# A change to a kernel

A Trainium2 kernel in raw Bass. Each change is traced through the code before it is run; then its result is given, and at the end why.

## The inputs

From the reference program:

~~~python
kernel_name = 'mk_hybrid_d1_jaxref_r8_09f96b'
~~~

The reference program's inputs, by name, type and shape:

~~~text
L0_attn_a_x: float32 [4, 256, 256]
L0_attn_a_w_dq: float32 [192, 256]
L0_attn_a_w_uq: float32 [256, 192]
L0_attn_a_w_dkv: float32 [64, 256]
L0_attn_a_w_uk: float32 [256, 64]
L0_attn_a_w_uv: float32 [256, 64]
L0_attn_a_w_qr: float32 [1024, 192]
L0_attn_a_w_kr: float32 [1024, 256]
L0_attn_a_w_out: float32 [256, 256]
L0_attn_b_Wq: float32 [256, 256]
L0_attn_b_Wk: float32 [256, 64]
L0_attn_b_Wv: float32 [256, 64]
L0_attn_b_Wo: float32 [256, 256]
L0_ffn_router_w: float32 [8, 256]
L0_ffn_Wg: float32 [8, 688, 256]
L0_ffn_Wu: float32 [8, 688, 256]
L0_ffn_Wd: float32 [8, 256, 688]
~~~

## The kernel

This version passes the check below. Parts that the changes do not touch are left out, as marked.

~~~python
import math
from contextlib import ExitStack
import numpy as np
import concourse.bass as bass
from concourse import mybir
F32 = mybir.dt.float32
BF16 = mybir.dt.bfloat16
U16 = mybir.dt.uint16
I32 = mybir.dt.int32
U32 = mybir.dt.uint32
ALU = mybir.AluOpType
ACT = mybir.ActivationFunctionType
AX = mybir.AxisListType.X
P = 128
B, S, D = 4, 256, 256
T = B * S
NT = T // P
KD = D // P
EPS = 1e-5
HA, HDA, RD, CQ, CKV = 16, 16, 64, 192, 64
# ... lines 21 to 24 left out
CQH = CQ // 2
RA = 96
PARTS = 3
# ... lines 28 to 30 left out
E, I, TOPK = 8, 688, 2
IH = I // 2
GU = 2 * I
CH = [115, 115, 115, 115, 114, 114]
CO = [0, 115, 230, 345, 460, 574]
ROUTED = T * TOPK
SLOTS_T = (ROUTED - E) // P + E
SLOTS = SLOTS_T * P
def shape_constants():
    def bf16(x):
        return (np.ascontiguousarray(x, dtype=np.float32).view(np.uint32) >> 16).astype(np.uint16)
# ... lines 42 to 52 left out
    masks = np.stack([np.concatenate([none, diag], 1), np.concatenate([diag.T, none], 1)], 1)
    sel = np.arange(PARTS * 32)[:, None] % 32 == np.arange(32)[None, :]
    tri = q[:, None] < q[None, :]
    e = np.arange(E, dtype=np.float32)
    small = np.concatenate([
        e,
        np.repeat(e[:, None], E, 1).T.reshape(-1) * P,
        (e[None, :] < e[:, None]).astype(np.float32).reshape(-1),
        np.arange(24, dtype=np.float32),
    ]).astype(np.float32)
# ... lines 63 to 69 stand in the diff
        def sb(name, shape, dt):
            return ctx.enter_context(nc.sbuf_tensor(name, shape, dt))
        def sem(name):
            return ctx.enter_context(nc.semaphore(name))
        wgu = sb("wgu", [P, E * KD * GU], F32)
        R1 = sb("R1", [P, E * 6 * D], F32)
        R2 = sb("R2", [P, 6144], F32)
        xres = sb("xres", [P, NT, D], F32)
        XN = sb("XN", [P, NT * D], F32)
        xnT = sb("xnT", [P, KD, T], F32)
# ... lines 80 to 85 left out
        ident = sb("ident_sb", [P, P], F32)
# ... lines 87 to 89 left out
        xn = XN[:, :].rearrange("p (t d) -> p t d", t=NT)
# ... lines 91 to 121 left out
        nmax = XN[:, 1536:1600].rearrange("p (q h) -> p q h", q=2)
        nrem = XN[:, 1600:1664].rearrange("p (q h) -> p q h", q=2)
        rec = XN[:, 1664:1672].rearrange("p (q j) -> p q j", q=2)
        nparts = XN[:, 1672:1768].bitcast(BF16).rearrange("p (q n h) -> p q n h", q=2, n=PARTS)
# ... lines 126 to 128 left out
        bst = stat[:, 0:NT * 6].rearrange("p (t n) -> p t n", t=NT)
        mv = stat[:, 48:48 + NT * 2].rearrange("p (t n) -> p t n", t=NT)
        var = stat[:, 64:72]
        std = stat[:, 72:80]
        rstd = stat[:, 80:88]
        slot = stat[:, 88:104].bitcast(I32)
        w01 = sb("w01", [P, 2, NT], F32)
# ... lines 136 to 141 left out
        yo = R2[:, o:o + 512].rearrange("p (n d) -> p n d", n=2); o += 512
        rw = R2[:, o:o + KD * E].rearrange("p (k e) -> p k e", k=KD); o += KD * E
# ... lines 144 to 151 left out
        ntl = R2[:, o:o + E]; o += E
        base = R2[:, o:o + E]; o += E
        posb = R2[:, o:o + 64].rearrange("p (t e) -> p t e", t=NT); o += 64
        slf = R2[:, o:o + 16]; o += 16
        ecm = R2[0:1, o:o + 24 * 7].rearrange("p (i e) -> p i e", e=7); o += 168
        eidf = R2[0:1, o:o + 24]; o += 24
        eid = R2[0:1, o:o + 24].bitcast(I32); o += 24
        dlt = R2[:, o:o + NT]; o += NT
        ex1 = R2[:, o:o + NT]; o += NT
        den = R2[:, o:o + NT]; o += NT
# ... lines 162 to 167 stand in the diff
        qsb = [st[0:RBZ, 0:HB * S // 2].bitcast(BF16).rearrange("p (h s) -> p h s", h=HB) for st in heads_b]
        ksb = [st[0:RBZ, HB * S // 2:].bitcast(BF16).rearrange("p (h s) -> p h s", h=KVB) for st in heads_b]
        vall = R2[:, 5120:5120 + NT * 64].rearrange("p (t n) -> p t n", t=NT)
        rtb = PTR[:, 0:2048].rearrange("p (m c a s) -> p m c a s", m=2, c=2, a=2)
        rsb = PTR[:, 2048:3072].rearrange("p (m a s) -> p m a s", m=2, a=2)
        rem = XN[:, 0:512].rearrange("p (a s) -> p a s", a=2)
        qparts = XN[:, 512:2048].bitcast(BF16).rearrange("p (m n a s) -> p m n a s", m=2, n=PARTS, a=2)
# ... lines 175 to 250 stand in the diff
            return (GB, (lambda h: qsb[b % 2][:, h, :]), (lambda h: ksb[b % 2][:, h // 4, :]), (lambda h: h // 4), HDB,
                    SCALE_B, wob)
# ... lines 253 to 255 left out
        def banks(l, g, shifted):
            first = 3 * (g % 2) if l == 0 else 0 if shifted else 3
            return BK[first:first + 3]
        def scores_tensor(l, b, g):
            s = AT[l]
            G, q, k, v, hd, scale, wo = heads(l, b)
            bank = banks(l, g, False)
            if g == 0 and l == 0:
                if b == 0:
                    nc.tensor.wait_ge(PA["evac_v"], 2 * len(BY_V))
                    nc.tensor.wait_ge(PA["evac_s"], 2 * len(BY_S))
                nc.tensor.wait_ge(PA["placed_k"], b * PLACED_K + PLACED_K)
                nc.tensor.wait_ge(s["placed"], b * PLACED_A + PLACED_A)
            if g == 0 and l == 2:
                if b == 0:
                    nc.tensor.wait_ge(PB["vall"], 1)
                    nc.tensor.wait_ge(PB["prod"], B + 1)
                nc.tensor.wait_ge(s["placed"], b * PLACED_B + PLACED_B)
            if g == G // 2 and l == 2:
                nc.tensor.wait_ge(PB["placed_2"], b * PLACED_B + PLACED_B)
            def free(i):
                if l == 2:
                    later(nc.tensor, s["maxima"], max(3 * (b * G + g - 1) + i + 1, 0))
                    if i == 2 and g == 0:
                        later(nc.tensor, s["max_e"], b)
                elif i == 0 and g >= 2:
                    nc.tensor.wait_ge(s["maxima"], b * 3 * G + 3 * (g - 1))
# ... lines 283 to 303 left out
            nc.tensor.wait_ge(s["lo"], b + 1)
# ... lines 305 to 315 left out
                nc.tensor.wait_ge(s["max_e"], b + 1)
            def free(i):
                if l == 2:
                    later(nc.tensor, s["exps"], max(3 * (b * G + g - 1) + i + 1, 0))
                elif i == 0 and g < 2:
                    nc.tensor.wait_ge(s["maxima"], (b + 1) * 3 * G)
                elif i == 0:
                    nc.tensor.wait_ge(s["exps"], b * 3 * G + 3 * (g - 1))
# ... lines 324 to 350 left out
            nc.tensor.wait_ge(s["exps"], b * 3 * G + 3 * (g + 1))
            later(nc.tensor, s["pv_e"], b * G + g)
            if g == (2 if l else 0):
                later(nc.tensor, s["added"], b)
            if g == 0 and l == 0:
                nc.tensor.wait_ge(PA["evac_s"], (b + 1) * len(BY_S))
            elif g == 0:
                nc.tensor.wait_ge(s["values"], b + 1)
# ... lines 359 to 370 left out
            nc.tensor.wait_ge(s["pv_e"], b * G + g + 1)
# ... lines 372 to 377 left out
        def all_t_tensor(l, b):
            s = AT[l]
            G = heads(l)[0]
            nc.tensor.wait_ge(s["divided"], b * G + G)
            for kk in range(KD):
                for t in range(2):
                    last = nc.tensor.transpose(BK[7][:, (2 * kk + t) * P:(2 * kk + t + 1) * P],
                                               otok[:, t, kk * P:(kk + 1) * P], ident[:, :])
            last.then_inc(s["all_t"], 1)
        def project_tensor(l, b):
            s = AT[l]
            G, wo = heads(l)[0], heads(l)[6]
            nc.tensor.wait_ge(s["all_e"], b + 1)
            if l == 2 and b < B - 1:
                nc.tensor.wait_ge(s["pv_e"], (b + 1) * G + 2)
            for t in range(2):
                for kk in range(KD):
                    last = nc.tensor.matmul(BK[6][:, t * D:(t + 1) * D], oT[:, kk, t * P:(t + 1) * P], wo[:, kk, :],
                                            start=kk == 0, stop=kk == KD - 1)
            last.then_inc(s["projected"], 1)
        def add_vector(l, b):
# ... lines 399 to 401 left out
            nc.vector.tensor_tensor(xb, xb, BK[6][:, :].rearrange("p (q d) -> p q d", q=2), ALU.add).then_inc(s["added"], 1)
        def maxima_vector(l, b, g):
            s = AT[l]
            G = heads(l)[0]
            bank = banks(l, g, False)
            nc.vector.wait_ge(s["scores"], b * 3 * G + 3 * g + 1)
            nc.vector.tensor_reduce(nmax[:, 0, 4 * g:4 * g + 4], bank[0][:, :].rearrange("p (n s) -> p n s", n=4),
                                    AX, ALU.max, negate=True).then_inc(s["maxima"], 1)
            for i in range(2):
                nc.vector.wait_ge(s["scores"], b * 3 * G + 3 * g + 2 + i)
                nc.vector.tensor_reduce(nmax[:, 1, 4 * g + 2 * i:4 * g + 2 * i + 2],
                                        bank[1 + i][:, :].rearrange("p (n s) -> p n s", n=2),
                                        AX, ALU.max, negate=True).then_inc(s["maxima"], 1)
        def parts_vector(l, b):
            s = AT[l]
            G = heads(l)[0]
# ... lines 418 to 429 stand in the diff
            n = b * heads(l)[0] + g
            nc.vector.wait_ge(s["pv"], n + 1)
            later(nc.vector, s["out_t"], max(n - 1, 0))
            nc.vector.tensor_copy(oun[:, g % 2, :], BK[6][:, 0:S]).then_inc(s["pv_e"], 1)
        def divide_vector(l, b, g):
            s = AT[l]
# ... lines 436 to 443 stand in the diff
                                    tt[:, :, :, 0:hd], rec[:, :, :, None].broadcast_to([P, 2, 4, hd]),
                                    ALU.mult).then_inc(s["divided"], 1)
        def max_scalar(l, b):
            s = AT[l]
            nc.scalar.wait_ge(s["max_t"], b + 1)
            nc.scalar.activation(nTs[b % 2][:, :], BK[5 if l else 7][0:PARTS * 32, :].bitcast(BF16)[:, 0:S],
                                 ACT.Copy).then_inc(s["max_e"], 1)
        def exps_scalar(l, b, g):
            s = AT[l]
            G, scale = heads(l)[0], heads(l)[5]
            n = b * G + g
            for i in range(3):
                nc.scalar.wait_ge(s["shifted"], 3 * n + i + 1)
                if i == 0:
                    later(nc.scalar, s["pv"], max(n - 1, 0))
                nc.scalar.activation(PT[:, g % 2, i, :], banks(l, g, True)[i][:, :], ACT.Exp, scale=scale).then_inc(s["exps"], 1)
        def out_scalar(l, b):
            s = AT[l]
            nc.scalar.wait_ge(s["all_t"], b + 1)
            nc.scalar.activation(oT[:, :, :], BK[7][:, :].rearrange("p (k s) -> p k s", k=KD), ACT.Copy).then_inc(s["all_e"], 1)
        def attend_a_tensor(b):
            max_tensor(0, b)
            nc.tensor.wait_ge(AT[0]["max_e"], b + 1)
            if 0 < b < B - 1:
                nc.tensor.wait_ge(PA["evac_v"], (b + 2) * len(BY_V))
                nc.tensor.wait_ge(PA["evac_s"], (b + 2) * len(BY_S))
# ... lines 470 to 521 left out
        def attend_b_vector():
# ... lines 523 to 525 left out
            for n in range(RUN + 3):
                b, g = n // GB, n % GB
                ahead = scores_in(n)
# ... lines 529 to 558 left out
        def wait_item(eng, b, i):
            if i in BY_V:
                eng.wait_ge(PA["evac_v"], b * len(BY_V) + BY_V.index(i) + 1)
# ... lines 562 to 567 stand in the diff
                if i >= 6:
                    wait_item(nc.tensor, b, i - 6)
                elif b == 1:
                    wait_item(nc.tensor, 0, i + 6 if i else 12)
                elif b > 1 and i == 0:
                    nc.tensor.wait_ge(AT[0]["maxima"], b * 3 * GA)
                if i == 0:
                    ops = [(bk[0:CQH, m * S:(m + 1) * S], wdq[:, kk, m * CQH:(m + 1) * CQH], xb[kk], kk)
                           for m in range(2) for kk in range(KD)]
                elif i == 1:
                    ops = [(bk[0:CKV, 0:S], wdkv[:, kk, :], xb[kk], kk) for kk in range(KD)]
                elif i < 6:
                    ops = [(bk[:, a * S:(a + 1) * S], wkr[:, kk, ((i - 2) * 2 + a) * P:((i - 2) * 2 + a + 1) * P], xb[kk], kk)
                           for a in range(2) for kk in range(KD)]
                elif i == 6:
                    ops = [(bk[:, m * S:(m + 1) * S], wuq[:, kk, m * P:(m + 1) * P], cqT[:, kk, :], kk)
                           for m in range(2) for kk in range(2)]
                elif i == 7:
                    wait_item(nc.tensor, b, 1)
                    ops = [(bk[:, m * S:(m + 1) * S], wuk[:, m * P:(m + 1) * P], ckvT[:, :], None) for m in range(2)]
                elif i == 8:
                    ops = [(bk[:, m * D:(m + 1) * D], ckvT[:, m * P:(m + 1) * P], wuv[:, :], None) for m in range(2)]
                else:
                    ops = [(bk[:, a * S:(a + 1) * S], wqr[:, kk, ((i - 9) * 2 + a) * P:((i - 9) * 2 + a + 1) * P], cqT[:, kk, :], kk)
                           for a in range(2) for kk in range(2)]
                for dst, w, r, kk in ops:
                    last = nc.tensor.matmul(dst, w, r, start=kk in (0, None), stop=kk in (1, None))
# ... lines 595 to 600 left out
                    nc.vector.tensor_copy(ckvT[:, :], bk[0:CKV, 0:S]).then_inc(PA["evac_v"], 1)
# ... lines 602 to 634 left out
                nc.gpsimd.tensor_tensor(dst[:, 1, :], t[:, 0, 1, :], t[:, 1, 0, :], ALU.add).then_inc(PA["summed"], 1)
# ... lines 636 to 651 left out
        def project_b_tensor():
            s = PB
            for i in range(B + 1):
                bk = BK[i % 2]
                if i >= 2:
                    nc.tensor.wait_ge(s["prod"], i - 1)
                for a in range(2):
                    if i >= 1:
                        for kk in range(KD):
                            last = nc.tensor.matmul(bk[:, a * S:(a + 1) * S], wqb[:, kk, a * P:(a + 1) * P],
                                                    xnT[:, kk, (i - 1) * S:i * S], start=kk == 0, stop=kk == KD - 1)
                    else:
                        for b in range(B):
                            for kk in range(KD):
                                last = nc.tensor.matmul(bk[32 * b:32 * b + 32, a * S:(a + 1) * S],
# ... lines 667 to 669 left out
                last.then_inc(s["item"], 1)
            for t in range(NT):
                for kk in range(KD):
                    last = nc.tensor.matmul(BK[2][:, t * 64:(t + 1) * 64], xnT[:, kk, t * P:(t + 1) * P],
                                            wkvb[:, kk, 64:128], start=kk == 0, stop=kk == KD - 1)
            last.then_inc(s["item"], 1)
        def project_b_vector():
            s = PB
            def split(i):
                hi, mid, lo = (qparts[:, i % 2, n, :, :] for n in range(PARTS))
                rs = rsb[:, i % 2, :, :]
                nc.vector.wait_ge(s["summed"], i + 1)
                if i == 2:
# ... lines 683 to 694 stand in the diff
                table = rope if i >= 1 else ropek
                nc.vector.wait_ge(s["item"], i + 1)
                if i >= 2:
                    nc.vector.wait_ge(s["summed"], i - 1)
                nc.vector.tensor_tensor(rtb[:, i % 2, 0, :, :], bk, table[:, 0, None, :].broadcast_to([P, 2, S]), ALU.mult)
                nc.vector.tensor_tensor(rtb[:, i % 2, 1, :, :], bk, table[:, 1, None, :].broadcast_to([P, 2, S]),
                                        ALU.mult).then_inc(s["prod"], 1)
# ... lines 702 to 704 left out
            nc.vector.wait_ge(s["stored0"], 16 * 2)
            nc.vector.wait_ge(s["stored1"], 16 * 2)
        def project_b_gpsimd():
            s = PB
            for i in range(B + 1):
                m = i % 2
                nc.gpsimd.wait_ge(s["prod"], i + 1)
                if i >= 2:
                    nc.gpsimd.wait_ge(s["lo"], i - 1)
                nc.gpsimd.tensor_tensor(rsb[:, m, 0, :], rtb[:, m, 0, 0, :], rtb[:, m, 1, 1, :], ALU.subtract)
                nc.gpsimd.tensor_tensor(rsb[:, m, 1, :], rtb[:, m, 0, 1, :], rtb[:, m, 1, 0, :], ALU.add).then_inc(s["summed"], 1)
            nc.gpsimd.wait_ge(s["summed"], B + 1)
            nc.gpsimd.memset(heads_b[1][64:RBZ, :], 0.0).then_inc(s["zeroed"], 1)
# ... lines 718 to 727 left out
        def store_b_scalar():
            for i in range(B + 1):
                nc.scalar.wait_ge(PB["lo"], i + 1)
                for b in range(B) if i == 0 else [i - 1]:
                    if i == 0:
                        dst, src, stored = k_d[b], qparts[32 * b:32 * b + 32, 0, :, :, :], PB["stored_k"]
                    else:
                        dst, src, stored = q_d[b], qparts[:, i % 2, :, :, :], PB[f"stored{i % 2}"]
                    nc.scalar.dma_start(dst.rearrange("(m i) h s -> (i h) m s", i=HDB // 2),
                                        src.rearrange("p n a s -> p (n a) s")).then_inc(stored, 16)
        def place_b_sync(b):
# ... lines 739 to 746 left out
            for half in range(2):
                if b >= 2:
                    nc.sync.wait_ge(AT[2]["shifted"], (b - 2) * 3 * GB + (half + 1) * 3 * GB // 2)
# ... lines 750 to 757 left out
        def route_tensor(l):
            s = FF[l]
            for t in range(NT):
                for kk in range(KD):
                    last = nc.tensor.matmul(BK[7][:, t * E:(t + 1) * E], xnT[:, kk, t * P:(t + 1) * P], rw[:, kk, :],
                                            start=kk == 0, stop=kk == KD - 1)
            last.then_inc(s["logits"], 1)
            nc.tensor.wait_ge(s["count"], 1)
            for t in range(NT + 1):
                for u in range(t + 1) if t < NT else range(NT):
                    if t < NT:
                        lhsT = tri if u == t else onesb
                        stop = u == t
                    else:
                        lhsT, stop = onesb, u == NT - 1
# ... lines 773 to 788 stand in the diff
            v.tensor_tensor(dlt, mx[:, :, 1], mx[:, :, 0], ALU.subtract).then_inc(s["dlt"], 1)
            link(*[v.max_index(mi[:, t, :], mx[:, t, :], lg[:, t, :]) for t in range(NT)])
            link(v.tensor_copy(idf, mi[:, :, 0:2].rearrange("p t k -> p k t")))
            link(*[v.tensor_tensor(oh[:, k, :, :], small[:, None, 0:E].broadcast_to([P, NT, E]),
                                   idf[:, k, :, None].broadcast_to([P, NT, E]), ALU.is_equal) for k in range(TOPK)])
            v.tensor_tensor(cnt.rearrange("p (t e) -> p t e", t=NT), oh[:, 0, :, :], oh[:, 1, :, :], ALU.add).then_inc(s["count"], 1)
            v.wait_ge(s["exp1"], 1)
            link(v.tensor_scalar_add(den, ex1, 1.0))
            link(v.reciprocal(w01[:, 0, :], den))
            link(v.tensor_tensor(w01[:, 1, :], ex1, w01[:, 0, :], ALU.mult))
            v.wait_ge(s["rank1"], 1)
# ... lines 800 to 810 left out
            v.tensor_copy(slot, slf).then_inc(s["slot"], 1)
            link(v.tensor_tensor(ecm, small[0:1, 136:160, None].broadcast_to([1, 24, 7]),
                                 base[0:1, None, 1:E].broadcast_to([1, 24, 7]), ALU.is_ge))
            link(v.tensor_reduce(eidf, ecm, AX, ALU.add))
            v.tensor_copy(eid, eidf).then_inc(s["eid"], 1)
        def route_scalar(l):
            s = FF[l]
            nc.scalar.wait_ge(s["dlt"], 1)
            nc.scalar.activation(ex1, dlt, ACT.Exp).then_inc(s["exp1"], 1)
# ... lines 820 to 825 stand in the diff
            for t in range(NT):
                for k in range(TOPK):
# ... lines 828 to 845 stand in the diff
            later(nc.tensor, s["x_e"], i)
            for kk in range(KD):
                last = nc.tensor.transpose(BK[6][:, kk * P:(kk + 1) * P], xs[:, p, kk * P:(kk + 1) * P], ident[:, :])
            last.then_inc(s["x_t"], 1)
        def expert_of(i):
            return nc.tensor.value_load(eid[0:1, bass.ds(i, 1)], min_val=0, max_val=E - 1)
        def tile_up(l, i, n, p, e):
            s = FF[l]
            nc.tensor.wait_ge(s["x_e"], i + 1)
            for half in range(2):
                later(nc.tensor, s["hid"], 2 * i)
                for gu in range(2):
                    for kk in range(KD):
                        last = nc.tensor.matmul(BK[2 * half + gu][:, 0:IH], xsT[:, p, kk, :],
                                                wgu[:, bass.ds(e * (KD * GU) + (kk * GU + gu * I + half * IH), IH)],
                                                start=kk == 0, stop=kk == KD - 1)
                    last.then_inc(s["gu"], 1)
        def tile_hidden(l, i, n, p):
# ... lines 864 to 867 left out
            for c in range(6):
                last = nc.tensor.transpose(BK[4 + c // 4][0:CH[c], (c % 4) * P:(c % 4 + 1) * P],
# ... lines 870 to 872 left out
        def tile_down(l, i, n, p, e):
# ... lines 874 to 876 left out
            later(nc.tensor, s["y_e"], i)
            for c in range(6):
                last = nc.tensor.matmul(BK[7][:, 0:D], hT[0:CH[c], p, c, :],
# ... lines 880 to 940 left out
        def experts_scalar(l):
# ... lines 942 to 957 left out
            tile_scalar_2(l, SLOTS_T - 1, (SLOTS_T - 1) // 2, 0)
            tile_scalar_y(l, SLOTS_T - 1, (SLOTS_T - 1) // 2, 0)
        def experts_vector(l):
            tile_vector(l, 0, 0, 0)
            with nc.vector.Fori(0, (SLOTS_T - 1) // 2) as r:
                tile_vector(l, 2 * r + 1, r, 1)
                tile_vector(l, 2 * r + 2, r + 1, 0)
        def experts_sync(l):
            s = FF[l]
# ... lines 967 to 1010 stand in the diff
        @block.sync
# ... lines 1012 to 1018 stand in the diff
            for dst, src in ((wdq, "wdq"), (wdkv, "wdkv"), (wkr, "wkr"), (wuq, "wuq"), (wuk, "wuk"), (wuv, "wuv"),
                             (wqr, "wqr"), (woa, "woa")):
                sp.dma_start(dst, dr[src]).then_inc(s_wa, 16)
            sp.wait_ge(s_wa, 16 * 8)
            for e in range(3):
                load_gate_up(e)
            for dst, src in ((wqb[:, :, :], "wqb"), (wkvb[:, :, :], "wkvb"), (wob[:, :, :], "wob")):
                sp.dma_start(dst, dr[src].rearrange("(k p) n -> p k n", p=P)).then_inc(s_wb, 16)
            sp.wait_ge(s_init, INIT)
            for b in range(B):
                place_a_sync(b)
            sp.wait_ge(AT[0]["shifted"], (B - 1) * 3 * GA)
            sp.wait_ge(PA["placed_k"], B * PLACED_K)
            sp.wait_ge(AT[0]["placed"], B * PLACED_A)
            wdv = R1[:, :].rearrange("p (e m) -> p e m", e=E)
            for e in range(E):
                sp.dma_start(wdv[0:CH[0], e, 0:4 * D], dr["wd4"][e]).then_inc(s_wd, 16)
                sp.dma_start(wdv[0:CH[5], e, 4 * D:6 * D], dr["wd2"][e]).then_inc(s_wd, 16)
            sp.wait_ge(AT[0]["pv"], (B - 1) * GA)
            for e in range(3, E):
                if e == 5:
                    sp.wait_ge(AT[0]["shifted"], B * 3 * GA)
# ... lines 1041 to 1046 stand in the diff
            sp.dma_start(ropek, dr["rope_k"]).then_inc(s_const, 16)
            place_b_sync(0)
            for b in range(1, B):
                place_b_sync(b)
            sp.wait_ge(AT[2]["shifted"], (B - 1) * 3 * GB)
            for e in range(6, E):
# ... lines 1053 to 1062 stand in the diff
            pool.memset(PTR[:, :], 0.0).then_inc(s_init, 1)
            pool.memset(vaug[:, :], 1.0).then_inc(s_init, 1)
            pool.memset(vaug2, 1.0).then_inc(s_init, 1)
            pool.memset(R1[0:32, 0:2 * HA * S], 0.0).then_inc(s_init, 1)
            pool.memset(room(ODD, 2 * HA * S)[0:32, :], 0.0).then_inc(s_init, 1)
            pool.wait_ge(s_init, INIT)
# ... lines 1069 to 1086 stand in the diff
            project_a_vector(1)
            for b in range(B):
                maxima_a_vector(b)
                if 0 < b < B - 1:
# ... lines 1091 to 1110 stand in the diff
            act.wait_ge(s_init, INIT)
            project_a_scalar(0)
            project_a_scalar(1)
# ... lines 1114 to 1128 left out
            norm_scalar(3)
            route_scalar(3)
            experts_scalar(3)
# ... lines 1132 to 1139 stand in the diff
            for b in range(B):
                for g in range(GA):
# ... lines 1142 to 1145 left out
                if 0 < b < B - 1:
                    project_a_tensor(b + 1)
# ... lines 1148 to 1166 stand in the diff
    import concourse.bacc as bacc
    from concourse.bass_utils import run_bass_kernel_spmd
    a = {n: np.asarray(v) for n, v in inputs.items()}
# ... lines 1170 to 1173 left out
    def chunked(w, k):
        return w.T.reshape(k, -1, w.shape[0]).transpose(1, 0, 2)
    def even_odd(w, h):
        return w.reshape(D, h, HDB // 2, 2).transpose(0, 3, 2, 1).reshape(D, -1)
    down = a["L0_ffn_Wd"].transpose(0, 2, 1)
# ... lines 1179 to 1194 left out
    dr = {n: nc.dram_tensor(f"in_{n}", v.shape, mybir.dt.from_np(v.dtype), kind="ExternalInput").ap()
# ... lines 1196 to 1200 left out
~~~

## The check

Each version is built for the chip and then run in the instruction-level simulator with its race detector on. The run must end, and the outputs must be finite and agree with the reference within bounds. A version can fail by a data race, a semaphore race, a deadlock, NaN or inf, wrong values, a read of memory that it has not written, or a refusal by the build. The simulator fills memory that was never written with NaN and refuses most reads of bytes that still belong to an earlier tile. The race detector takes semaphore waits and drains, with what follows from them, as order. Queue order serves between TensorE's matmuls and transposes, except in the row-tile case below; on another engine it does not order a compute instruction's write after an earlier compute instruction's read, whatever the distance. It also counts as data races, when nothing orders them, two engines on one PSUM bank and 32-partition quadrant, reads included; two matmuls from different row tiles of one tiling mode into one bank and quadrant; and two Pool instructions in which different Q7 cores both read or both write the same 16 partitions, the cores being counted from each operand's start partition. A wait on an engine's compute instruction covers its earlier compute instructions. Most reads of SBUF or PSUM bytes last written under another tensor's name are refused, padding included.

## Change 1, to the kernel above

~~~diff
--- before.py
+++ after.py
@@ -63,7 +63,9 @@
     small = np.broadcast_to(small, (P, small.size)).copy()
     return {"rope_a": rope_a, "rope_b": rope_b, "rope_k": rope_k, "masks": bf16(masks), "sel": bf16(sel), "tri": bf16(tri),
             "ident": np.eye(P, dtype=np.float32), "identb": bf16(np.eye(P)),
-            "onesb": bf16(np.ones((P, P))), "small": small}
+            "onesb": bf16(np.ones((P, P))), "small": small,
+            "ids": (np.arange(TOPK * NT)[None, :] * P + q[:, None]).astype(np.int32),
+            "unused": (TOPK * T + np.arange(SLOTS)[:, None]).astype(np.int32)}
 def build_hybrid(nc, dr, out):
     ctx = ExitStack()
     with ctx:
@@ -162,6 +164,8 @@
         tri = R2[:, o:o + 64].bitcast(BF16); o += 64
         onesb = R2[:, o:o + 64].bitcast(BF16); o += 64
         small = R2[:, o:o + 160]; o += 160
+        ids = R2[:, o:o + 16].bitcast(I32); o += 16
+        rows = R2[:, o:o + 2].bitcast(I32); o += 2
         assert o <= 6144, o
         yg = PTR[:, 0:2048].rearrange("p (n k d) -> p n k d", n=4, k=2)
         heads_b = [room(6 * KD * GU, (HB + KVB) * S // 2), R2[:, 0:(HB + KVB) * S // 2]]
@@ -175,76 +179,89 @@
         ropek = R2[:, 5632:6144].rearrange("p (c s) -> p c s", c=2)
         BK = [ctx.enter_context(nc.psum_tensor(f"bank{i}", [P, 512], F32)) for i in range(8)]
         xs_d = nc.dram_tensor("slots_in", [SLOTS, D], F32, kind="Internal").ap()
-        ys_d = nc.dram_tensor("slots_out", [SLOTS, D], F32, kind="Internal").ap()
+        y_d = nc.dram_tensor("rows_out", [TOPK * T + SLOTS, D], F32, kind="Internal").ap()
+        rows_d = {l: nc.dram_tensor(f"row_of_slot{l}", [SLOTS, 1], I32, kind="Internal").ap() for l in (1, 3)}
         q_d = nc.dram_tensor("q_parts", [B, PARTS * HDB, HB, S], BF16, kind="Internal").ap()
         k_d = nc.dram_tensor("k_parts", [B, PARTS * HDB, KVB, S], BF16, kind="Internal").ap()
         s_const = sem("s_const")
-        s_x = sem("s_x")
+        s_x = [sem(f"s_x{b}") for b in range(B)]
         s_wa = sem("s_wa")
         s_wb = sem("s_wb")
         s_wgu = sem("s_wgu")
         s_wd = sem("s_wd")
+        s_rows = sem("s_rows")
         s_zero = sem("s_zero")
         s_init = sem("s_init")
         s_out = sem("s_out")
+        s_own = sem("s_own")
         def named(prefix, names):
             return {n: sem(f"{prefix}_{n}") for n in names.split()}
-        LN = [named(f"ln{l}", "own vareps root normed transposed evac_s evac_v") for l in range(4)]
-        AN = ("placed values scores maxima hi rest mid lo max_t max_e shifted exps pv pv_e out_t recips "
+        LN = [named(f"ln{l}", "vareps root normed transposed evac") for l in range(4)]
+        AN = ("placed values scores maxima lo max_t max_e shifted exps pv pv_e out_t "
               "divided all_t all_e projected added")
         AT = {0: named("at0", AN), 2: named("at2", AN)}
         PA = named("pa", "item evac_s evac_v summed placed_k")
-        PB = named("pb", "placed_2 item prod summed hi rest mid lo stored_k stored0 stored1 zeroed vall")
-        FN = ("own consts logits count rank1 "
+        PB = named("pb", "placed_2 item prod summed lo stored_k stored0 stored1 zeroed vall")
+        FN = ("consts logits count rank1 "
               "slot eid dlt exp1 scatter xs0 xs1 x_t x_e gu silu hid hid_t hte_v hte_s "
-              "down y_e ys0 ys1 g0 g1 g2 g3 added")
+              "down y_e row0 row1 rows ys0 ys1 g0 g1 g2 g3 added")
         FF = {1: named("ff1", FN), 3: named("ff3", FN)}
         def later(eng, sem, count):
             if not (isinstance(count, int) and count == 0):
                 eng.wait_ge(sem, count)
-        def norm_vector(l, x_ready):
+        own = [0]
+        def link(*ops):
+            for op in ops:
+                op.then_inc(s_own, 1)
+            own[0] += len(ops)
+            nc.vector.wait_ge(s_own, own[0])
+        def stats_vector(l, b, x_ready=None):
             s = LN[l]
-            for t in range(NT):
-                if x_ready is not None:
-                    nc.vector.wait_ge(*x_ready(t))
-                nc.vector.bn_stats(bst[:, t, :], xres[:, t, :]).then_inc(s["own"], 1)
-            for t in range(NT):
-                nc.vector.wait_ge(s["own"], t + 1)
-                nc.vector.bn_aggr(mv[:, t, :], bst[:, t, :]).then_inc(s["own"], 1)
-            nc.vector.wait_ge(s["own"], 2 * NT)
-            nc.vector.tensor_scalar_add(var, mv[:, :, 1], EPS).then_inc(s["vareps"], 1)
-            nc.vector.wait_ge(s["root"], 1)
-            nc.vector.reciprocal(rstd, std).then_inc(s["own"], 1)
-            nc.vector.wait_ge(s["own"], 2 * NT + 1)
-            for t in range(NT):
-                nc.vector.tensor_scalar(xn[:, t, :], xres[:, t, :], mv[:, t, 0:1], rstd[:, t:t + 1],
-                                        ALU.subtract, ALU.mult).then_inc(s["normed"], 1)
-            for t in range(1, NT, 2):
-                nc.vector.wait_ge(s["transposed"], t + 1)
-                nc.vector.tensor_copy(xnT[:, :, t * P:(t + 1) * P],
-                                      BK[t % 4][:, 0:KD * P].rearrange("p (k s) -> p k s", k=KD)
-                                      ).then_inc(s["evac_v"], 1)
+            v = nc.vector
+            tiles = range(2 * b, 2 * b + 2)
+            if x_ready is not None:
+                v.wait_ge(*x_ready)
+            link(*[v.bn_stats(bst[:, t, :], xres[:, t, :]) for t in tiles])
+            link(*[v.bn_aggr(mv[:, t, :], bst[:, t, :]) for t in tiles])
+            v.tensor_scalar_add(var[:, 2 * b:2 * b + 2], mv[:, 2 * b:2 * b + 2, 1], EPS).then_inc(s["vareps"], 1)
+        def normed_vector(l, b):
+            s = LN[l]
+            v = nc.vector
+            v.wait_ge(s["root"], b + 1)
+            link(v.reciprocal(rstd[:, 2 * b:2 * b + 2], std[:, 2 * b:2 * b + 2]))
+            for t in range(2 * b, 2 * b + 2):
+                last = v.tensor_scalar(xn[:, t, :], xres[:, t, :], mv[:, t, 0:1], rstd[:, t:t + 1],
+                                       ALU.subtract, ALU.mult)
+                last.then_inc(s["normed"], 1)
+        def root_scalar(l, b):
+            s = LN[l]
+            nc.scalar.wait_ge(s["vareps"], b + 1)
+            nc.scalar.activation(std[:, 2 * b:2 * b + 2], var[:, 2 * b:2 * b + 2], ACT.Sqrt).then_inc(s["root"], 1)
+        def evac_scalar(l, b):
+            s = LN[l]
+            nc.scalar.wait_ge(s["transposed"], b + 1)
+            nc.scalar.activation(xnT[:, :, b * S:(b + 1) * S], BK[b][:, :].rearrange("p (k s) -> p k s", k=KD),
+                                 ACT.Copy).then_inc(s["evac"], 1)
+        def norm_tensor(l, b):
+            s = LN[l]
+            nc.tensor.wait_ge(s["normed"], 2 * b + 2)
+            for k in range(KD):
+                for t in range(2):
+                    last = nc.tensor.transpose(BK[b][:, k * S + t * P:k * S + (t + 1) * P],
+                                               xn[:, 2 * b + t, k * P:(k + 1) * P], ident[:, :])
+            last.then_inc(s["transposed"], 1)
+        def norm_vector(l, ahead):
+            for b in range(B + 1):
+                if b < B:
+                    stats_vector(l, b, ahead(b))
+                if b >= 1:
+                    normed_vector(l, b - 1)
         def norm_scalar(l):
-            s = LN[l]
-            nc.scalar.wait_ge(s["vareps"], 1)
-            nc.scalar.activation(std, var, ACT.Sqrt).then_inc(s["root"], 1)
-            for t in range(0, NT, 2):
-                nc.scalar.wait_ge(s["transposed"], t + 1)
-                nc.scalar.activation(xnT[:, :, t * P:(t + 1) * P],
-                                     BK[t % 4][:, 0:KD * P].rearrange("p (k s) -> p k s", k=KD),
-                                     ACT.Copy).then_inc(s["evac_s"], 1)
-        def norm_tensor(l):
-            s = LN[l]
-            for t in range(NT):
-                nc.tensor.wait_ge(s["normed"], t + 1)
-                if t >= 4:
-                    nc.tensor.wait_ge(s["evac_v" if t % 2 else "evac_s"], (t - 4) // 2 + 1)
-                for k in range(KD):
-                    last = nc.tensor.transpose(BK[t % 4][:, k * P:(k + 1) * P], xn[:, t, k * P:(k + 1) * P], ident[:, :])
-                last.then_inc(s["transposed"], 1)
-        def wait_normed(eng, l):
-            eng.wait_ge(LN[l]["evac_s"], NT // 2)
-            eng.wait_ge(LN[l]["evac_v"], NT // 2)
+            for b in range(B + 1):
+                if b < B:
+                    root_scalar(l, b)
+                if b >= 1:
+                    evac_scalar(l, b - 1)
         def heads(l, b=0):
             if l == 0:
                 return GA, (lambda h: qst[b % 2][:, h, :]), (lambda h: kst[b % 2][:, h, :]), (lambda h: h), HDA, SCALE_A, woa
@@ -418,12 +435,9 @@
             nh = 4 * G
             nc.vector.wait_ge(s["maxima"], (b + 1) * 3 * G)
             later(nc.vector, s["max_t"], b)
-            nc.vector.tensor_copy(nparts[:, :, 0, 0:nh], nmax[:, :, 0:nh]).then_inc(s["hi"], 1)
-            nc.vector.wait_ge(s["hi"], b + 1)
-            nc.vector.tensor_tensor(nrem[:, :, 0:nh], nmax[:, :, 0:nh], nparts[:, :, 0, 0:nh], ALU.subtract).then_inc(s["rest"], 1)
-            nc.vector.wait_ge(s["rest"], b + 1)
-            nc.vector.tensor_copy(nparts[:, :, 1, 0:nh], nrem[:, :, 0:nh]).then_inc(s["mid"], 1)
-            nc.vector.wait_ge(s["mid"], b + 1)
+            link(nc.vector.tensor_copy(nparts[:, :, 0, 0:nh], nmax[:, :, 0:nh]))
+            link(nc.vector.tensor_tensor(nrem[:, :, 0:nh], nmax[:, :, 0:nh], nparts[:, :, 0, 0:nh], ALU.subtract))
+            link(nc.vector.tensor_copy(nparts[:, :, 1, 0:nh], nrem[:, :, 0:nh]))
             nc.vector.tensor_tensor(nparts[:, :, 2, 0:nh], nrem[:, :, 0:nh], nparts[:, :, 1, 0:nh], ALU.subtract).then_inc(s["lo"], 1)
         def pv_vector(l, b, g):
             s = AT[l]
@@ -436,8 +450,7 @@
             G, hd = heads(l)[0], heads(l)[4]
             tt = BK[7][:, 0:S].rearrange("p (q j c) -> p q j c", q=2, c=32)
             nc.vector.wait_ge(s["out_t"], b * G + g + 1)
-            nc.vector.reciprocal(rec[:, :, :], tt[:, :, :, hd]).then_inc(s["recips"], 1)
-            nc.vector.wait_ge(s["recips"], b * G + g + 1)
+            link(nc.vector.reciprocal(rec[:, :, :], tt[:, :, :, hd]))
             if g == 0:
                 later(nc.vector, s["all_t"], b)
             nc.vector.tensor_tensor(otok[:, :, 4 * g * hd:4 * (g + 1) * hd].rearrange("p q (j c) -> p q j c", j=4),
@@ -562,6 +575,8 @@
             else:
                 eng.wait_ge(PA["evac_s"], b * len(BY_S) + BY_S.index(i) + 1)
         def project_a_tensor(b):
+            if b < 2:
+                nc.tensor.wait_ge(LN[0]["evac"], B)
             xb = [xnT[:, kk, bass.ds(b * S, S)] for kk in range(KD)]
             for i in range(ITEMS):
                 bk = BK[i % 6]
@@ -683,12 +698,9 @@
                     nc.vector.wait_ge(s["stored_k"], 16 * B)
                 elif i > 2:
                     nc.vector.wait_ge(s[f"stored{i % 2}"], 16)
-                nc.vector.tensor_copy(hi, rs).then_inc(s["hi"], 1)
-                nc.vector.wait_ge(s["hi"], i + 1)
-                nc.vector.tensor_tensor(rem[:, :, :], rs, hi, ALU.subtract).then_inc(s["rest"], 1)
-                nc.vector.wait_ge(s["rest"], i + 1)
-                nc.vector.tensor_copy(mid, rem[:, :, :]).then_inc(s["mid"], 1)
-                nc.vector.wait_ge(s["mid"], i + 1)
+                link(nc.vector.tensor_copy(hi, rs))
+                link(nc.vector.tensor_tensor(rem[:, :, :], rs, hi, ALU.subtract))
+                link(nc.vector.tensor_copy(mid, rem[:, :, :]))
                 nc.vector.tensor_tensor(lo, rem[:, :, :], mid, ALU.subtract).then_inc(s["lo"], 1)
             for i in range(B + 1):
                 bk = BK[i % 2][:, :].rearrange("p (a s) -> p a s", a=2)
@@ -773,16 +785,10 @@
                     last = nc.tensor.matmul(BK[6][:, t * E:(t + 1) * E], lhsT[:, :], cnt[:, u * E:(u + 1) * E],
                                             start=u == 0, stop=stop)
             last.then_inc(s["rank1"], 1)
-        owned = {1: 0, 3: 0}
         def route_vector(l):
             s = FF[l]
             v = nc.vector
-            def link(*ops):
-                for op in ops:
-                    op.then_inc(s["own"], 1)
-                owned[l] += len(ops)
-                v.wait_ge(s["own"], owned[l])
-            v.wait_ge(s["consts"], 16 * 4)
+            v.wait_ge(s["consts"], 16 * 5)
             v.wait_ge(s["logits"], 1)
             link(v.tensor_copy(lg, BK[7][:, 0:NT * E].rearrange("p (t e) -> p t e", t=NT)))
             link(*[v.max(mx[:, t, :], lg[:, t, :]) for t in range(NT)])
@@ -820,6 +826,7 @@
         def scatter_gpsimd(l):
             s = FF[l]
             nc.gpsimd.wait_ge(s["slot"], 1)
+            nc.gpsimd.wait_ge(s["consts"], 16 * 5)
             nc.gpsimd.wait_ge(LN[l]["normed"], NT)
             if l == 1:
                 nc.gpsimd.wait_ge(s_zero, 16)
@@ -828,18 +835,30 @@
                     nc.gpsimd.indirect_dma_start(
                         xs_d[:, :], bass.IndirectOffsetOnAxis(ap=slot[:, k * NT + t:k * NT + t + 1], axis=0),
                         xn[:, t, :], None).then_inc(s["scatter"], 16)
+            nc.gpsimd.wait_ge(s_rows, 16 * 2)
+            for t in range(NT):
+                for k in range(TOPK):
+                    nc.gpsimd.indirect_dma_start(
+                        rows_d[l][:, :], bass.IndirectOffsetOnAxis(ap=slot[:, k * NT + t:k * NT + t + 1], axis=0),
+                        ids[:, k * NT + t:k * NT + t + 1], None).then_inc(s["rows"], 16)
         def load_tile(l, i, n, p):
             s = FF[l]
             nc.sync.dma_start(xs[:, p, :], xs_d[bass.ds(i * P, P), :]).then_inc(s[f"xs{p}"], 16)
-        def store_tile(l, i, n, p):
-            s = FF[l]
-            nc.sync.wait_ge(s["y_e"], i + 1)
-            nc.sync.dma_start(ys_d[bass.ds(i * P, P), :], yo[:, p, :]).then_inc(s[f"ys{p}"], 16)
-        def tile_sync(l, i, n, p, load=True):
-            if load:
-                nc.sync.wait_ge(FF[l]["x_t"], i + 1)
-                load_tile(l, i + 2, n + 1, p)
-            store_tile(l, i - 2, n - 1, p)
+        def tile_sync(l, i, n, p):
+            nc.sync.wait_ge(FF[l]["x_t"], i + 1)
+            load_tile(l, i + 2, n + 1, p)
+        def load_rows(l, i, p):
+            nc.gpsimd.dma_start(rows[:, p:p + 1], rows_d[l][bass.ds(i * P, P), :]).then_inc(FF[l][f"row{p}"], 16)
+        def tile_gpsimd(l, i, n, p, nxt=True):
+            s = FF[l]
+            g = nc.gpsimd
+            g.wait_ge(s[f"row{p}"], 16 * (n + 1))
+            g.wait_ge(s["y_e"], i + 1)
+            g.indirect_dma_start(y_d[:, :], bass.IndirectOffsetOnAxis(ap=rows[:, p:p + 1], axis=0),
+                                 yo[:, p, :], None).then_inc(s[f"ys{p}"], 16)
+            if nxt:
+                g.wait_ge(s[f"ys{p}"], 16 * (n + 1))
+                load_rows(l, i + 2, p)
         def tile_transpose(l, i, n, p):
             s = FF[l]
             nc.tensor.wait_ge(s[f"xs{p}"], 16 * (n + 1))
@@ -967,44 +986,53 @@
             nc.sync.wait_ge(s["scatter"], 16 * TOPK * NT)
             load_tile(l, 0, 0, 0)
             load_tile(l, 1, 0, 1)
-            for i in range(2):
-                nc.sync.wait_ge(s["x_t"], i + 1)
-                load_tile(l, i + 2, 1, i)
-            with nc.sync.Fori(1, (SLOTS_T - 3) // 2) as r:
+            with nc.sync.Fori(0, (SLOTS_T - 3) // 2) as r:
                 tile_sync(l, 2 * r, r, 0)
                 tile_sync(l, 2 * r + 1, r, 1)
             tile_sync(l, SLOTS_T - 3, (SLOTS_T - 3) // 2, 0)
-            for i in range(SLOTS_T - 2, SLOTS_T + 2):
-                store_tile(l, i - 2, i // 2 - 1, i % 2)
-        def gather_gpsimd(l):
-            s = FF[l]
-            nc.gpsimd.wait_ge(s["ys0"], 16 * ((SLOTS_T + 1) // 2))
-            nc.gpsimd.wait_ge(s["ys1"], 16 * (SLOTS_T // 2))
+        def experts_gpsimd(l):
+            s = FF[l]
+            nc.gpsimd.wait_ge(s["rows"], 16 * TOPK * NT)
+            load_rows(l, 0, 0)
+            load_rows(l, 1, 1)
+            with nc.gpsimd.Fori(0, (SLOTS_T - 3) // 2) as r:
+                tile_gpsimd(l, 2 * r, r, 0)
+                tile_gpsimd(l, 2 * r + 1, r, 1)
+            tile_gpsimd(l, SLOTS_T - 3, (SLOTS_T - 3) // 2, 0)
+            tile_gpsimd(l, SLOTS_T - 2, (SLOTS_T - 3) // 2, 1, nxt=False)
+            tile_gpsimd(l, SLOTS_T - 1, (SLOTS_T - 1) // 2, 0, nxt=False)
+        def fetch_sync(l):
+            s = FF[l]
+            nc.sync.wait_ge(s["ys0"], 16 * ((SLOTS_T + 1) // 2))
+            nc.sync.wait_ge(s["ys1"], 16 * (SLOTS_T // 2))
+            rows = y_d[0:TOPK * T, :].rearrange("(k t p) d -> t p k d", k=TOPK, p=P)
             for t in range(NT):
                 if t >= 4:
-                    nc.gpsimd.wait_ge(s["added"], t - 3)
-                for k in range(TOPK):
-                    nc.gpsimd.indirect_dma_start(
-                        yg[:, t % 4, k, :], None, ys_d[:, :],
-                        bass.IndirectOffsetOnAxis(ap=slot[:, k * NT + t:k * NT + t + 1], axis=0)
-                    ).then_inc(s[f"g{t % 4}"], 16)
-        def combine_vector(l):
-            s = FF[l]
-            for t in range(NT):
-                nc.vector.wait_ge(s[f"g{t % 4}"], 32 * (t // 4 + 1))
-                nc.vector.scalar_tensor_tensor(out=xres[:, t, :], in0=yg[:, t % 4, 0, :], scalar=w01[:, 0, t:t + 1],
-                                               in1=xres[:, t, :], op0=ALU.mult, op1=ALU.add).then_inc(s["own"], 1)
-                owned[l] += 1
-                nc.vector.wait_ge(s["own"], owned[l])
-                nc.vector.scalar_tensor_tensor(out=xres[:, t, :], in0=yg[:, t % 4, 1, :], scalar=w01[:, 1, t:t + 1],
-                                               in1=xres[:, t, :], op0=ALU.mult, op1=ALU.add).then_inc(s["added"], 1)
+                    nc.sync.wait_ge(s["added"], t - 3)
+                nc.sync.dma_start(yg[:, t % 4, :, :], rows[t]).then_inc(s[f"g{t % 4}"], 16)
+                if l == 3 and t >= 4:
+                    output_sync(t - 4)
+        def output_sync(t):
+            nc.sync.wait_ge(FF[3]["added"], t + 1)
+            nc.sync.dma_start(out[t * P:(t + 1) * P, :], xres[:, t, :]).then_inc(s_out, 16)
+        def combine_vector(l, b):
+            s = FF[l]
+            v = nc.vector
+            for t in range(2 * b, 2 * b + 2):
+                v.wait_ge(s[f"g{t % 4}"], 16 * (t // 4 + 1))
+                link(v.scalar_tensor_tensor(out=xres[:, t, :], in0=yg[:, t % 4, 0, :], scalar=w01[:, 0, t:t + 1],
+                                                      in1=xres[:, t, :], op0=ALU.mult, op1=ALU.add))
+                v.scalar_tensor_tensor(out=xres[:, t, :], in0=yg[:, t % 4, 1, :], scalar=w01[:, 1, t:t + 1],
+                                       in1=xres[:, t, :], op0=ALU.mult, op1=ALU.add).then_inc(s["added"], 1)
+            return s["added"], 2 * b + 2
         def load_gate_up(e):
             nc.sync.dma_start(wgu[:, e * KD * GU:(e + 1) * KD * GU].rearrange("p (k n) -> p k n", k=KD),
                               dr["wgu"][e].rearrange("(k p) n -> p k n", p=P)).then_inc(s_wgu, 16)
         def route_consts_sync(l):
             s = FF[l]
             nc.sync.wait_ge(AT[l - 1]["projected"], B)
-            for dst, src in ((tri.bitcast(U16), "tri"), (onesb.bitcast(U16), "onesb"), (small, "small"), (rw, "rw")):
+            for dst, src in ((tri.bitcast(U16), "tri"), (onesb.bitcast(U16), "onesb"), (small, "small"), (rw, "rw"),
+                             (ids, "ids")):
                 nc.sync.dma_start(dst, dr[src]).then_inc(s["consts"], 16)
         INIT = 5
         block = ctx.enter_context(nc.Block())
@@ -1012,7 +1040,7 @@
         def _(sp):
             xd = dr["x"].rearrange("(t p) d -> p t d", p=P)
             for t in range(0, NT, 2):
-                sp.dma_start(xres[:, t:t + 2, :], xd[:, t:t + 2, :]).then_inc(s_x, 16)
+                sp.dma_start(xres[:, t:t + 2, :], xd[:, t:t + 2, :]).then_inc(s_x[t // 2], 16)
             for dst, src in ((ident[:, :], "ident"), (identb[:, :].bitcast(U16), "identb"), (masks[:, :, :].bitcast(U16), "masks"),
                              (sel[:, :].bitcast(U16), "sel"), (rope[:, :, :], "rope_a")):
                 sp.dma_start(dst, dr[src]).then_inc(s_const, 16)
@@ -1041,6 +1069,7 @@
                 load_gate_up(e)
             route_consts_sync(1)
             experts_sync(1)
+            fetch_sync(1)
             sp.wait_ge(PA["evac_v"], B * len(BY_V))
             sp.dma_start(rope[:, :, :], dr["rope_b"]).then_inc(s_const, 16)
             sp.wait_ge(FF[1]["eid"], 1)
@@ -1053,10 +1082,9 @@
                 load_gate_up(e)
             route_consts_sync(3)
             experts_sync(3)
-            od = out.rearrange("(t p) d -> p t d", p=P)
-            for t in range(NT):
-                sp.wait_ge(FF[3]["added"], t + 1)
-                sp.dma_start(od[:, t, :], xres[:, t, :]).then_inc(s_out, 16)
+            fetch_sync(3)
+            for t in range(NT - 4, NT):
+                output_sync(t)
             sp.wait_ge(s_out, 16 * NT)
         @block.gpsimd
         def _(pool):
@@ -1069,18 +1097,20 @@
             pool.wait_ge(s_wa, 16 * 8)
             pool.dma_start(xs_d.rearrange("(n p) d -> p n d", p=P),
                            PTR[:, None, 0:D].broadcast_to([P, SLOTS_T, D])).then_inc(s_zero, 16)
+            for l in (1, 3):
+                pool.dma_start(rows_d[l], dr["unused"]).then_inc(s_rows, 16)
             for b in range(B):
                 project_a_gpsimd(b)
             scatter_gpsimd(1)
-            gather_gpsimd(1)
+            experts_gpsimd(1)
             pool.wait_ge(AT[0]["pv"], B * GA)
             pool.memset(vaug[:, :], 1.0).then_inc(s_init, 1)
             project_b_gpsimd()
             scatter_gpsimd(3)
-            gather_gpsimd(3)
+            experts_gpsimd(3)
         @block.vector
         def _(dve):
-            norm_vector(0, lambda t: (s_x, 16 * 4))
+            norm_vector(0, lambda b: (s_x[b], 16))
             dve.memset(nparts[:, :, :, :], 0.0)
             dve.wait_ge(s_const, 16 * 5)
             project_a_vector(0)
@@ -1091,20 +1121,20 @@
                     project_a_vector(b + 1)
                 attend_a_vector(b)
             add_vector(0, B - 1)
-            norm_vector(1, lambda t: (AT[0]["added"], B))
+            norm_vector(1, lambda b: (AT[0]["added"], B))
             route_vector(1)
             experts_vector(1)
             dve.wait_ge(FF[1]["gu"], 4 * SLOTS_T)
             dve.memset(heads_b[0][64:RBZ, :], 0.0).then_inc(PB["zeroed"], 1)
-            combine_vector(1)
-            norm_vector(2, lambda t: (FF[1]["added"], t + 1))
+            norm_vector(2, lambda b: combine_vector(1, b))
             dve.wait_ge(s_const, 16 * 7)
             project_b_vector()
             attend_b_vector()
-            norm_vector(3, lambda t: (AT[2]["added"], B))
+            norm_vector(3, lambda b: (AT[2]["added"], B))
             route_vector(3)
             experts_vector(3)
-            combine_vector(3)
+            for b in range(B):
+                combine_vector(3, b)
         @block.scalar
         def _(act):
             norm_scalar(0)
@@ -1132,8 +1162,8 @@
         @block.tensor
         def _(pe):
             pe.wait_ge(s_const, 16 * 5)
-            norm_tensor(0)
-            wait_normed(pe, 0)
+            for b in range(B):
+                norm_tensor(0, b)
             pe.wait_ge(s_wa, 16 * 8)
             project_a_tensor(0)
             project_a_tensor(1)
@@ -1148,19 +1178,22 @@
                 attend_a_tensor(b)
             all_t_tensor(0, B - 1)
             project_tensor(0, B - 1)
-            norm_tensor(1)
-            wait_normed(pe, 1)
-            pe.wait_ge(FF[1]["consts"], 16 * 4)
+            for b in range(B):
+                norm_tensor(1, b)
+            pe.wait_ge(LN[1]["evac"], B)
+            pe.wait_ge(FF[1]["consts"], 16 * 5)
             route_tensor(1)
             experts_tensor(1)
-            norm_tensor(2)
-            wait_normed(pe, 2)
+            for b in range(B):
+                norm_tensor(2, b)
+            pe.wait_ge(LN[2]["evac"], B)
             pe.wait_ge(s_wb, 16 * 3)
             project_b_tensor()
             attend_b_tensor()
-            norm_tensor(3)
-            wait_normed(pe, 3)
-            pe.wait_ge(FF[3]["consts"], 16 * 4)
+            for b in range(B):
+                norm_tensor(3, b)
+            pe.wait_ge(LN[3]["evac"], B)
+            pe.wait_ge(FF[3]["consts"], 16 * 5)
             route_tensor(3)
             experts_tensor(3)
 def kernel(**inputs):
~~~

### Trace

1. Hunks in order.
- Constants: adds `ids` [128, 16] int32 and `unused` [SLOTS, 1] int32.
- R2 map: adds `ids` (16 words) and `rows` (2 words) before the assert.
- DRAM and semaphores: `ys_d` becomes `y_d` [TOPK*T+SLOTS, D]; adds `rows_d`; `s_x` is split into four; adds `s_rows`, `s_own`, `row0`, `row1`, `rows`; drops `own`, `hi`, `rest`, `mid`, `recips`, and merges `evac_s`/`evac_v` into `evac`.
- Norm: rewritten per batch of two tiles, banks BK[0..3], touching `stat`, XN, xnT. All evacuation moves to Scalar.
- `parts_vector`, `divide_vector`, `split`: `link` on `s_own`.
- `project_a_tensor`: waits `LN[0]["evac"]`.
- Routing: five constants per layer; scatter also writes slot-to-row numbers.
- Expert loops: the store moves from sync to an indirect Pool DMA; the gather becomes plain sync loads into `yg`.
- Combine: per batch, one DMA per tile. Output: tiles 0..3 inside `fetch_sync(3)`, tiles 4..7 after it.
- Engine bodies: call sites follow; `norm_vector(0, ...)` still stands directly before `dve.memset(nparts...)`.

2. Sizes. ROUTED = 2048, SLOTS_T = 2040//128 + 8 = 23, SLOTS = 2944. `y_d` has 2048 + 2944 = 4992 rows. `ids` reaches 15*128+127 = 2047 and `unused` runs 2048..4991, all distinct, so in-bounds and without duplicates within one DMA. R2 grows by 18 words; its total depends on lines left out, so the assert cannot be formed.

3. Semaphore budget. LN 5*4 = 20, AN 17*2 = 34, PA 5, PB 10, FN 31*2 = 62, singles 10 plus `s_x` 4: 145, under the 256 that the Trainium skill's overview gives.

4. Can `s_own` be met by other increments? Only `link` increments it, each time on the Vector engine, followed by a wait for the whole running count. Every wait therefore covers all earlier linked operations. It closes at `nc.vector.wait_ge(s_own, own[0])`.

5. Norm progress. Vector: stats 0, stats 1, normed 0, stats 2, normed 1, and so on to normed 3. Scalar: root 0, root 1, evac 0, root 2, evac 1. Normed 0 needs `root` 1, already signalled by root 0. Evac 0 needs `transposed` 1, which needs `normed` 2 from normed 0; root 2 needs `vareps` 3 from stats 2, which waits on nothing from evac. The last trip, evac 3, needs `transposed` 4 from `normed` 8. There is no cycle. Each bank holds KD*S = 512 fp32 columns, written by four transposes at k*256 + t*128 and read back as "(k s)". The layout matches.

6. What the removed block took with it. The old `norm_vector` ended with `for t in range(1, NT, 2): nc.vector.wait_ge(s["transposed"], t + 1)`. Its last trip, t = 7, waited `transposed` >= 8, meaning PE had read every xn tile. The new `norm_vector` ends in `normed_vector(l, 3)`, whose only waits are `root` >= 4 and the `link` of the reciprocal. What does Vector write next, and where?

7. Layer 0: `norm_vector(0, lambda b: (s_x[b], 16))` is followed at once by `dve.memset(nparts[:, :, :, :], 0.0)`; `dve.wait_ge(s_const, 16 * 5)` comes after it. `nparts = XN[:, 1672:1768]`. With xn as "(t d)" and D = 256, tile 6 is XN[:, 1536:1792]. The memset thus covers columns 136..231 of tile 6 on all 128 partitions.

8. The reader is PE: `norm_tensor(0, 3)` waits `s["normed"]` >= 8, then transposes `xn[:, 2 * b + t, k * P:(k + 1) * P]` for k = 0, 1 and t = 0, 1. With b = 3, t = 0 that is tile 6, columns 0..127 and 128..255. The k = 1 transpose reads XN[1664:1792], which contains all 96 memset words. `normed` reaches 8 when tile 7's `tensor_scalar` completes, and the memset is the next Vector instruction.

9. Does anything order them? PE's wait covers Vector work up to tile 7, not the later memset. The memset waits for no PE signal: `transposed` is now waited on only in `evac_scalar`, by Scalar, and Vector waits on nothing of Scalar's after `root` 4. That count comes from root 3, which precedes evac 3 on Scalar; its own wait is on `vareps`, and evac 0 and evac 1 ahead of it wait for `transposed` only up to 2. The Trainium skill's overview states that engines run in parallel and synchronise only through semaphores. No edge exists in either direction, so this is a write/read race on SBUF. It would also put zeros into xnT if the memset lands first, which is likely because three PE transposes or an earlier `s_const` wait may still lie ahead.

10. The same loss at the other norms. After norm 1 and norm 3 Vector enters `route_vector`, which waits `logits`, produced by PE after its transposes; the XN reads are covered. After norm 2, `project_b_vector` waits `item` before its products, and `split` waits `summed`, which follows `prod` and hence `item`; PE's item work comes after `norm_tensor(2, ...)`. Those three close, leaving only layer 0.

11. Expert store. Pool Fori r = 0..9 covers i = 0..19, then 20, 21, 22 with n = 10, 10, 11. Loads of rows are 0, 1, then i+2 for i = 0..20, ending at 22. For i = 0 the wait is `row0` >= 16; for i = 10 it is n = 5, `row0` >= 96; for i = 22, `row0` >= 192, after twelve loads. A row slot is reloaded only after `ys{p}` >= 16*(n+1), so the index read has finished. Final `ys0` is 192 and `ys1` is 176, as `fetch_sync` waits.

12. Row table. `rows_d` gets `unused` by two Pool DMAs; the scatters wait `s_rows` >= 32, the full count, and table loads wait `rows` >= 256. The skill's DMA page requires a completion wait between dependent DMAs, and these supply it. `ids` is covered by `consts` >= 80.

13. Sync loads: i = 0..19 fetch tiles 2..21, and i = 20 fetches 22, each after `x_t` i+1. Combine waits `g` 16 for t < 4 and 32 for t >= 4, one DMA each; tile t reloads its `yg` slot after `added` t-3. Output of tiles 0..3 is inside the fetch and 4..7 after it, giving `s_out` 128. These counts agree.

14. Weighing: the only fault found is the unordered `memset(nparts)` against PE's transpose of tile 6 in layer 0. It lacks an order on every schedule and is met near the start of the run. Wrong values could follow, but the race detector should report first. Forecast: failure by a data race on XN[:, 1672:1768].

Verdict before the run: it fails with a data race (chance of passing: 3 in 100).

### Result

The version failed with a data race.

~~~text
RaceCondition: Single-core race (core 0)
WRITE(XN) without proper synchronization with prior op WRITE(XN) which is DVE instruction #31, but this WRITE is only synchronized with DVE instructions through #30.
Prior Instruction I-1005 : DVE TensorScalarPtr wait:S[s_own]>=20 out=[dt.float32@XN_set+1536:[[2048, 128], [1, 256]]] in=[dt.float32@xres_set+1536:[[2048, 128], [1, 256]], dt.float32@stat_set+60:[[112, 128], [1, 1]], dt.float32@stat_set+86:[[112, 128], [1, 1]]] op0=AluOpType.subtract reverse0=False op1=AluOpType.mult reverse1=False apply_transpose=False is_tensor_scalar_addr=False is_scalar_tensor_tensor=False is_tensor_tensor_scan=False negate_second_output=False  update:S[ln0_normed]++1
Current Instruction I-1007 : DVE Memset out=[dt.uint32@XN_set+1672:[[2048, 128], [1, 96]]] mode=Const constant=0 
~~~

## Trying a fix

Steps 6 to 9 found the missing wait before `dve.memset(nparts...)`. The message reports the write side: instruction #31, tile 6's `tensor_scalar` into XN+1536, overlaps the memset at XN+1672 (96 words). The memset is ordered only through #30, by its `s_own` wait >= 20. `transposed` >= 4 orders both write and reads.

~~~diff
--- before.py
+++ after.py
@@ -1112,4 +1112,5 @@
         def _(dve):
             norm_vector(0, lambda b: (s_x[b], 16))
+            dve.wait_ge(LN[0]["transposed"], B)
             dve.memset(nparts[:, :, :, :], 0.0)
             dve.wait_ge(s_const, 16 * 5)
~~~

`transposed` reaches 4 only after PE has waited for `normed` >= 8 and transposed tiles 6 and 7, so the memset follows tile 6's write and its reads. PE needs nothing from Vector beyond `normed` and the `s_const` loads, and batch 3 has its own bank, so no cycle arises. No count changes. The remaining risk is a second fault in the new Pool stores, the R2 total or left-out lines, none of which the first run reached. Chance of passing: 77 in 100.

The patched version passed the check.

The run confirms that one wait clears the reported race and that the check finds no second fault behind it; the version was not run on a chip. The patch cures the fault: it orders Vector's earlier writes and PE's reads. The memset gives up its overlap with PE's last transposes. In the cause, "by its `s_own` wait" is wrong: that wait stands on tile 6's TensorScalarPtr, and the memset has none. The try also lists the `s_const` loads among what PE needs from Vector; sync issues them. The forecast's "none of which the first run reached" fails for the R2 total: its assert is met in the build.

## Why change 1 failed

The rule comes from the message and the check: a Vector write over an earlier Vector write must be ordered by a wait or a drain, or by what follows from one; the order of the Vector queue does not serve. Before the change, the last odd evacuation's `nc.vector.wait_ge(s["transposed"], t + 1)` supplied it and covered PE's reads too.

On a chip the named pair is unsettled. The unreported pair is real harm by the skill's rule on semaphores: PE's k = 1 transpose may read zeros (not run).

The trace in hindsight. Steps 6 to 9 decided it: they found the lost `transposed` wait and the overlap of `nparts` with tile 6. The message names a different pair from the trace's, two Vector writes; the trace never tested that pair, though the same missing wait causes both.

Step 9's "three PE transposes" holds for the last batch only if the endangered read is counted: the order is k = 0 t = 0, k = 0 t = 1, then k = 1 t = 0, so two precede it.

The recount of 145 semaphores, 23 tiles, `ys0` 192, `ys1` 176 and `s_out` 128 holds. The R2 total in step 2 rested on left-out lines; the first run got past the build, so the assert held. The patched version passed, which agrees with steps 10 to 13 finding no further fault.

To carry over. When a change removes a wait, as when it moves an evacuation to another engine, list what that wait ordered. Then check that something still orders each later write to the same bytes, under any name, after the other engines' accesses and after its own engine's earlier reads and writes.
